# A change to a kernel

A Trainium2 kernel in raw Bass. Each change is traced through the code before it is run; then its result is given, and at the end why.

## The inputs

From the reference program:

~~~python
kernel_name = 'mk_lm_tower_d1_tok_ids1024_r4_34e422'
~~~

The reference program's inputs, by name, type and shape:

~~~text
x: int32 [16, 128]
L0_tok_level_emb: float32 [32, 256]
L0_attn_Wq: float32 [256, 256]
L0_attn_bq: float32 [256]
L0_attn_Wk: float32 [256, 64]
L0_attn_bk: float32 [64]
L0_attn_Wv: float32 [256, 64]
L0_attn_bv: float32 [64]
L0_attn_Wo: float32 [256, 256]
L0_attn_bo: float32 [256]
L0_ffn_W1: float32 [1024, 256]
L0_ffn_b1: float32 [1024]
L0_ffn_W2: float32 [256, 1024]
L0_ffn_b2: float32 [256]
~~~

## The kernel

This version passes the check below. Parts that the changes do not touch are left out, as marked.

~~~python
from contextlib import ExitStack
import concourse.bass as bass
from concourse import mybir
F32 = mybir.dt.float32
F32R = mybir.dt.float32r
BF16 = mybir.dt.bfloat16
I32 = mybir.dt.int32
ALU = mybir.AluOpType
ACT = mybir.ActivationFunctionType
AX_X = mybir.AxisListType.X
P = 128
OPEN_TOKENS = (40, 91, 123)
CLOSE_TOKENS = (41, 93, 125)
EMB_SCALE = 0.15
EPS = 1e-5
ABSENT = -1e30
def level_tower(nc, x, emb, Wq, bq, Wk, bk, Wv, bv, Wo, bo, W1, b1, W2, b2, out):
    B, S = x.shape
    L, D = emb.shape
    KVD = Wk.shape[1]
    HD = 16
    KV = KVD // HD
    G = D // HD // KV
    F = W1.shape[0]
    KC = D // P
    FC = F // P
    BG = P // L
    NG = B // BG
    HALF = NG // 2
    H2 = G // 2
    GB = BG * KV
    RH = HALF * P
    VW = KVD + KV
    SCALE = float(HD) ** -0.5
    assert S == P and L == 32 and D == 2 * P and G == 4 and KV == 4 and NG == 4 and F % P == 0
    ctx = ExitStack()
    with ctx:
        def sb(name, shape, dt=F32):
            return ctx.enter_context(nc.sbuf_tensor(name, shape, dt))
        def sem(name):
            return ctx.enter_context(nc.semaphore(name))
        pswt = [ctx.enter_context(nc.psum_tensor(f"pswt{i}", [P, 512], F32)) for i in range(2)]
        psmisc = [ctx.enter_context(nc.psum_tensor(f"psmisc{i}", [P, 512], F32)) for i in range(2)]
        psg = [ctx.enter_context(nc.psum_tensor(f"psg{i}", [P, 512], F32)) for i in range(NG)]
        tok3 = sb("tok3", [3 * B, S], I32)
        emb1 = sb("emb1", [L, D])
        emb4 = sb("emb4", [P, D])
        wq = sb("wq", [P, KC, D])
        wqh = sb("wqh", [P, KC, 2, P])
        wk1 = sb("wk1", [P, KC, KVD])
        wk = sb("wk", [P, KC, 2, KVD])
        bkc = sb("bkc", [P, 1])
        bq2 = sb("bq2", [2, P])
        wv = sb("wv", [P, KC, KVD])
        bvr = sb("bvr", [1, KVD])
        wo = sb("wo", [P, H2, D])
        bo_bc = sb("bo_bc", [P, D])
        b2_bc = sb("b2_bc", [P, D])
        b1c = sb("b1c", [P, FC])
# ... lines 60 to 66 stand in the diff
        seld = sb("seld", [3 * B, B], BF16)
        sele = sb("sele", [B, P], BF16)
        seln = sb("seln", [P, B], BF16)
        two = sb("two", [2, 2 * L])
        above = sb("above", [B, P])
        gone = sb("gone", [P, P], BF16)
        ones16 = sb("ones16", [B, P], BF16)
        bm = sb("bm", [P, BG])
        km = sb("km", [P, KV])
# ... lines 76 to 82 stand in the diff
        jlev = sb("jlev", [P, P], I32)
        jseq = sb("jseq", [B, P], I32)
        opc = sb("opc", [3 * B, 2])
# ... lines 86 to 88 left out
        rep = sb("rep", [P, P], BF16)
        mhalf = sb("mhalf", [P, 1])
        opened = sb("opened", [3 * B, S])
# ... lines 92 to 98 stand in the diff
        cb = sb("cb", [P, NG, BG], BF16)
        cpos = sb("cpos", [P, B])
        st1 = sb("st1", [L, 6])
        mv1 = sb("mv1", [L, 2])
        ve1 = sb("ve1", [L, 1])
        rs1 = sb("rs1", [L, 1])
        xn1 = sb("xn1", [L, D])
        xT1 = sb("xT1", [P, KC, L])
        xT4 = sb("xT4", [P, KC, BG, L])
# ... lines 108 to 111 left out
        vo = sb("vo", [P, VW])
        voc = sb("voc", [P, B, VW])
        eb = sb("eb", [P, D])
        pmx = sb("pmx", [P, 2, P])
        pmT = sb("pmT", [P, 2, P])
        top = sb("top", [P, 2, P])
        mhi = sb("mhi", [P, P], F32R)
        ms = sb("ms", [P, P], F32R)
        et = sb("et", [P, NG, BG, P])
        rec = sb("rec", [P, NG, GB])
        cn = sb("cn", [P, NG, BG * KVD])
        cT = sb("cT", [P, NG, H2, BG, L])
        hq = sb("hq", [P, NG, D])
        hb = sb("hb", [P, NG, D])
        st2 = sb("st2", [P, NG, 6])
        mv2 = sb("mv2", [P, NG, 2])
        ve2 = sb("ve2", [P, NG])
        rs2 = sb("rs2", [P, NG])
        mr2 = sb("mr2", [P, NG])
# ... lines 131 to 142 stand in the diff
        NH = 2 * FC
        hr = sb("hr", [P, NHR, RH])
        hh = sb("hh", [P, NH, RH], F32R)
        hl = sb("hl", [P, NH, RH], F32R)
        fin = sb("fin", [P, NG, D])
        osb = aw[:].rearrange("p w n -> p (w n)").rearrange("p (g b d) -> p g b d", g=NG, b=BG)
        d_tok, d_emb, d_emb4, d_wq, d_wk, d_wv, d_bq, d_bk, d_bv = (sem("d_" + n) for n in "tok emb emb4 wq wk wv bq bk bv".split())
        d_bo, d_b1, d_b2 = (sem("d_" + n) for n in "bo b1 b2".split())
        d_w1 = [sem(f"d_w1_{i}") for i in range(2)]
        d_w2 = [sem(f"d_w2_{i}") for i in range(2)]
# ... lines 153 to 155 left out
        c_iota = sem("c_iota")
        c_misc = sem("c_misc")
        c_pnum = sem("c_pnum")
        c_ident = sem("c_ident")
# ... lines 160 to 166 left out
        c_sel = sem("c_sel")
        c_bm = sem("c_bm")
        c_mod = sem("c_mod")
        c_rep = sem("c_rep")
# ... lines 171 to 173 left out
        c_row = sem("c_row")
# ... lines 175 to 183 left out
        v_code = sem("v_code")
        v_endx = sem("v_endx")
        p_ends = sem("p_ends")
        v_top = sem("v_top")
# ... lines 188 to 191 left out
        v_cpos = sem("v_cpos")
# ... lines 193 to 195 left out
        g_rs1 = sem("g_rs1")
        v_xn1 = sem("v_xn1")
        p_xT1 = sem("p_xT1")
# ... lines 199 to 205 stand in the diff
        v_ktm = sem("v_ktm")
        v_khi = sem("v_khi")
        v_klo = sem("v_klo")
        a_qhi = sem("a_qhi")
# ... lines 210 to 216 stand in the diff
        a_pmT = sem("a_pmT")
        p_max = sem("p_max")
        a_mhi = sem("a_mhi")
        v_ms = sem("v_ms")
# ... lines 221 to 234 left out
        g_mr2 = sem("g_mr2")
        a_xn2 = sem("a_xn2")
        p_xT2 = sem("p_xT2")
# ... lines 238 to 250 stand in the diff
        v_hh = sem("v_hh")
        v_hl = sem("v_hl")
        p_acc = sem("p_acc")
# ... lines 254 to 260 left out
        def rounded_by_dve(n):
            return sum(m in ROUND_ON_VECTOR for m in range(n + 1))
        block = ctx.enter_context(nc.Block())
# ... lines 264 to 271 stand in the diff
        def _(sp):
            sp.dma_start(emb1[:], emb).then_inc(d_emb, 16)
            sp.dma_start(wk1[:], Wk.rearrange("(c p) n -> p c n", p=P)).then_inc(d_wk, 16)
            sp.dma_start(wq[:], Wq.rearrange("(c p) n -> p c n", p=P)).then_inc(d_wq, 16)
            sp.dma_start(bkc[:], bk.unsqueeze(0).unsqueeze(2).to_broadcast([2, KVD, 1])).then_inc(d_bk, 16)
            sp.dma_start(bq2[:], bq.rearrange("(k a e d) -> a e k d", k=KV, a=2, e=2)).then_inc(d_bq, 16)
            sp.dma_start(wv[:], Wv.rearrange("(c p) n -> p c n", p=P)).then_inc(d_wv, 16)
            sp.dma_start(bvr[:], bv.unsqueeze(0)).then_inc(d_bv, 16)
            for i in range(2):
                c = slice(i * FC // 2, (i + 1) * FC // 2)
                sp.dma_start(w1[:, c, :], w1_rows[:, c, :]).then_inc(d_w1[i], 16)
            for i in range(2):
                sp.dma_start(w2[:, i, :], w2_rows[:, i, :]).then_inc(d_w2[i], 16)
# ... lines 285 to 287 left out
            sp.dma_start(emb4[:], emb.unsqueeze(0).to_broadcast([BG, L, D])).then_inc(d_emb4, 16)
            sp.dma_start(bo_bc[:], bo.unsqueeze(0).to_broadcast([P, D])).then_inc(d_bo, 16)
            sp.dma_start(b1c[:], b1.rearrange("(p j) -> p j", j=FC)).then_inc(d_b1, 16)
            sp.dma_start(b2_bc[:], b2.unsqueeze(0).to_broadcast([P, D])).then_inc(d_b2, 16)
            out_t = out.rearrange("b s d -> s b d")
            for g in range(NG):
                for e in range(2):
# ... lines 295 to 298 left out
                    b0 = g * BG + 2 * e
                    sp.dma_start(out_t[:, b0:b0 + 2, :], osb[:, g, 2 * e:2 * e + 2, :]).then_inc(d_out, 16)
            sp.wait_ge(d_out, 16 * 2 * NG)
        @block.gpsimd
        def _(pool):
            nc.gpsimd.iota(pidx[:], pattern=[[0, 1]], base=0, channel_multiplier=1).then_inc(c_iota, 1)
            nc.gpsimd.iota(ridx[:], pattern=[[-1, P]], base=P, channel_multiplier=1).then_inc(c_iota, 1)
            nc.gpsimd.iota(jdx[:], pattern=[[1, GB]], base=0, channel_multiplier=0).then_inc(c_iota, 1)
# ... lines 307 to 309 left out
            nc.gpsimd.memset(clip[:].rearrange("b (s e) -> b s e", e=2)[:, :, 0:1], float(1 - L)).then_inc(c_clip, 1)
            nc.gpsimd.iota(jseq[:], pattern=[[BG, NG], [0, 2], [1, BG], [0, KV]], base=0, channel_multiplier=0).then_inc(c_iota, 1)
            nc.gpsimd.iota(jlev[:], pattern=[[0, KV], [1, L]], base=0, channel_multiplier=0).then_inc(c_iota, 1)
            nc.gpsimd.memset(ones[:], 1.0).then_inc(c_ones, 1)
# ... lines 314 to 316 left out
            for i in range(2):
                nc.gpsimd.memset(reset[:, i].rearrange("p (k l) -> p k l", l=L)[:, :, i:i + 1], ABSENT).then_inc(c_reset, 1)
            pool.wait_ge(v_ve1, 1)
            pool.wait_ge(c_misc, 1)
# ... lines 321 to 338 stand in the diff
                c = slice(h * HALF, (h + 1) * HALF)
                pool.wait_ge(v_ve2, (h + 1) * HALF)
                nc.gpsimd.tensor_tensor(rs2[:, c], ve2[:, c], mhalf[:].to_broadcast([P, HALF]), ALU.pow).then_inc(g_rs2, 1)
                pool.wait_ge(g_rs2, h + 1)
                for g in gs:
                    nc.gpsimd.tensor_scalar(mr2[:, g:g + 1], mv2[:, g, 0:1], rs2[:, g:g + 1], -1.0, ALU.mult, ALU.mult).then_inc(g_mr2, 1)
                for g in gs:
                    nc.gpsimd.tensor_tensor(hb[:, g, :], hq[:, g, :], b2_bc[:], ALU.add).then_inc(g_hb, 1)
        @block.scalar
        def _(act):
            act.dma_start(tok3[:], x.unsqueeze(0).to_broadcast([3, B, S])).then_inc(d_tok, 16)
            act.wait_ge(v_warm, 2)
            nc.scalar.activation(tiny[0:1, 1:2], tiny[0:1, 0:1], ACT.Exp).then_inc(a_table, 1)
            def q_columns(k):
                return (wqh[:, k].rearrange("p a (e k d) -> p (a e) k d", e=2, k=KV),
                        wq[:, k, :].rearrange("p (k h d) -> p h k d", k=KV, h=G))
            act.wait_ge(d_wk, 16)
            nc.scalar.activation(wk[:], wk1[:].unsqueeze(2).to_broadcast([P, KC, 2, KVD]), ACT.Copy).then_inc(a_wk, 1)
            act.wait_ge(d_wq, 16)
            for k in range(KC):
                nc.scalar.activation(*q_columns(k), ACT.Copy).then_inc(a_wqh, 1)
            act.wait_ge(p_xT1, 1)
            nc.scalar.activation(xT1[:].rearrange("p k l -> p (k l)"), psmisc[0][:, 0:KC * L], ACT.Copy).then_inc(a_xT1, 1)
            def query_hi(i):
                act.wait_ge(p_q, 1)
                c = slice(64 * i, 64 * i + 64)
                nc.scalar.activation(qs[c, :].rearrange("p (a e l) -> p a e l", a=2, e=2)[:, :, i, :],
                                     psg[3][c, 0:2 * L].rearrange("p (a l) -> p a l", a=2), ACT.Copy).then_inc(a_qhi, 1)
            def prefix_out():
                act.wait_ge(p_pmT, 1)
                nc.scalar.activation(pmT[:].rearrange("p v n -> p (v n)"), psmisc[0][:, 0:2 * P], ACT.Copy).then_inc(a_pmT, 1)
# ... lines 370 to 387 stand in the diff
            def ctx_out(g):
                act.wait_ge(p_cT, g + 1)
                nc.scalar.activation(cT[:, g].rearrange("p e b l -> p (e b l)"), psg[g][:, 0:D], ACT.Copy).then_inc(a_cT, 1)
# ... lines 391 to 393 left out
            def x_hi(g):
                act.wait_ge(p_xT2, g + 1)
                nc.scalar.activation(xhi[:, :, g, :], psg[g][:, 0:KC * P].rearrange("p (k n) -> p k n", k=KC),
                                     ACT.Copy).then_inc(a_xhi, 1)
            def hidden(h, j):
                n = h * FC + j
# ... lines 400 to 404 left out
                nc.scalar.activation(hr[:, n % NHR, :], pswt[n % 2][:, 0:RH], ACT.Relu, bias=b1c[:, j:j + 1]).then_inc(a_hr, 1)
                if n not in ROUND_ON_VECTOR:
                    nc.scalar.activation(hh[:, n, :], pswt[n % 2][:, 0:RH], ACT.Relu, bias=b1c[:, j:j + 1]).then_inc(a_hh, 1)
            def result(g):
                for b in range(2):
                    act.wait_ge(p_out, g * BG + b + 1)
                    ins = nc.scalar.activation(osb[:, g, b, :], out_banks(g)[b][:, 0:D], ACT.Copy)
# ... lines 412 to 443 stand in the diff
            hidden(0, 5)
            norm_rows(2)
# ... lines 446 to 455 stand in the diff
            hidden(1, 3)
            result(0)
            hidden(1, 4)
# ... lines 459 to 465 left out
        def _(dve):
# ... lines 467 to 469 left out
            V.memset(opc[:, 0:1], float(OPEN_TOKENS[2])).then_inc(c_opc, 1)
            V.memset(opc[:, 1:2], float(CLOSE_TOKENS[2])).then_inc(c_opc, 1)
# ... lines 472 to 474 left out
            V.memset(opc[0:2 * B, 0:1], float(OPEN_TOKENS[1])).then_inc(c_opc, 1)
            V.memset(opc[0:2 * B, 1:2], float(CLOSE_TOKENS[1])).then_inc(c_opc, 1)
            dve.wait_ge(c_iota, 1)
            V.tensor_scalar(pint[:, 0:1], pidx[:], L - 1, None, ALU.bitwise_and).then_inc(c_mod, 1)
            V.tensor_scalar(pint[:, 1:2], pidx[:], 4, KV - 1, ALU.logical_shift_right, ALU.bitwise_and).then_inc(c_mod, 1)
            V.tensor_scalar(pint[:, 2:3], pidx[:], 5, None, ALU.logical_shift_right).then_inc(c_mod, 1)
            V.tensor_scalar(pint[:, 3:4], pidx[:], GB - 1, None, ALU.bitwise_and).then_inc(c_mod, 1)
            dve.wait_ge(c_opc, 4)
            V.memset(opc[0:B, 0:1], float(OPEN_TOKENS[0])).then_inc(c_opc, 1)
            V.memset(opc[0:B, 1:2], float(CLOSE_TOKENS[0])).then_inc(c_opc, 1)
            dve.wait_ge(c_mod, 4)
            V.tensor_copy(pnum[:], pint[:]).then_inc(c_pnum, 1)
            dve.wait_ge(c_iota, 2)
            V.tensor_scalar(identf[:], ridx[:], float(P), None, ALU.is_equal).then_inc(c_ident, 1)
            dve.wait_ge(c_pnum, 1)
            dve.wait_ge(c_iota, 3)
            V.tensor_scalar(seld[:], jdx[0:3 * B, :], pnum[0:3 * B, 3:4], None, ALU.is_equal).then_inc(c_seld, 1)
            V.tensor_scalar(two[:].rearrange("p (a l) -> p a l", a=2), jdx[0:2, 0:2].unsqueeze(2).to_broadcast([2, 2, L]),
                            pnum[0:2, 0:1], None, ALU.is_equal).then_inc(c_two, 1)
# ... lines 494 to 500 stand in the diff
            dve.wait_ge(d_tok, 16)
            dve.wait_ge(c_opc, 6)
            V.tensor_scalar(opened[:], tok3[:], opc[:, 0:1], None, ALU.is_equal).then_inc(v_cmp, 1)
# ... lines 504 to 507 left out
            V.scalar_tensor_tensor(drop[:].rearrange("b (s e) -> b s e", e=2)[:, :, 0], tok3[:], opc[:, 1:2], opened[:],
                                   ALU.is_equal, ALU.subtract).then_inc(v_drop, 1)
            dve.wait_ge(v_mv1, 1)
            V.tensor_scalar(ve1[:], mv1[:, 1:2], EPS / EMB_SCALE ** 2, None, ALU.add).then_inc(v_ve1, 1)
            V.tensor_scalar(selb[:].rearrange("p (n l) -> p n l", l=L), jdx[0:B, :].unsqueeze(2).to_broadcast([B, GB, L]),
                            pnum[0:B, 0:1], None, ALU.is_equal).then_inc(c_selb, 1)
            dve.wait_ge(c_iota, 4)
            V.tensor_scalar(sele[:], jseq[:], pnum[0:B, 0:1], None, ALU.is_equal).then_inc(c_sele, 1)
            def norm_table():
                dve.wait_ge(g_rs1, 1)
                V.tensor_scalar(xn1[:], emb1[:], mv1[:, 0:1], rs1[:, 0:1], ALU.subtract, ALU.mult).then_inc(v_xn1, 1)
            levels = lev[:].rearrange("b (s e) -> b s e", e=2)[:, :, 1]
            def level_scan():
                dve.wait_ge(p_drop, 1)
                dve.wait_ge(c_clip, 2)
                V.tensor_tensor_scan(lev[:], pswt[1][0:B, 0:2 * S], clip[:], 0.0, ALU.subtract, ALU.max).then_inc(v_lev, 1)
            def level_ends():
                dve.wait_ge(v_lev, 1)
                V.tensor_reduce(ends[:, 0:1], levels, AX_X, ALU.max).then_inc(v_ends, 1)
# ... lines 527 to 540 stand in the diff
                V.tensor_scalar(above[:], jlev[0:B, :], ends[:, 0:1], None, ALU.is_gt).then_inc(v_above, 1)
                dve.wait_ge(v_above, 1)
                dve.wait_ge(v_zero, 2)
                V.scalar_tensor_tensor(gone[0:B, :], jlev[0:B, :], ends[:, 1:2], above[:], ALU.is_lt, ALU.add).then_inc(v_gone, 1)
            def key_blocks():
# ... lines 546 to 548 left out
                V.scalar_tensor_tensor(ktm[:].rearrange("p (k l) -> p k l", k=KV),
                                       psmisc[1][:, 0:L].unsqueeze(1).to_broadcast([P, KV, L]), bkc[:, 0:1],
                                       km[:].unsqueeze(2).to_broadcast([P, KV, L]), ALU.add, ALU.mult).then_inc(v_ktm, 1)
# ... lines 552 to 554 left out
            def key_lo():
                dve.wait_ge(v_khi, 1)
                V.tensor_tensor(klo[:], ktm[:], khi[:].bitcast(F32), ALU.subtract).then_inc(v_klo, 1)
            def query_lo(i):
                c = slice(64 * i, 64 * i + 64)
                o = slice(64 - 64 * i, P - 64 * i)
                dve.wait_ge(a_qhi, i + 1)
                V.tensor_tensor(qs[o, :].rearrange("p (a e l) -> p a e l", a=2, e=2)[:, :, i, :],
                                psg[3][c, 0:2 * L].rearrange("p (a l) -> p a l", a=2),
                                qs[c, :].bitcast(F32).rearrange("p (a e l) -> p a e l", a=2, e=2)[:, :, i, :],
                                ALU.subtract).then_inc(v_qlo, 1)
            def level_onehot(i):
                dve.wait_ge(p_lev, 1)
                V.tensor_scalar(oh[:, 2 * i:2 * i + 2, :].rearrange("p g s -> p (g s)"), pswt[0][:, 256 * i:256 * (i + 1)], pnum[:, 0:1],
                                None, ALU.is_equal).then_inc(v_oh, 1)
            def level_counts(i):
                dve.wait_ge(v_oh, i + 1)
                V.tensor_reduce(cnt[:, 2 * i:2 * i + 2], oh[:, 2 * i:2 * i + 2, :].bitcast(F32), AX_X, ALU.add).then_inc(v_cnt, 1)
            def count_blocks():
# ... lines 574 to 592 stand in the diff
                V.tensor_tensor(vo[:, 0:KVD].rearrange("p (k d) -> p k d", k=KV),
                                pswt[0][:, 0:KVD].rearrange("p (k d) -> p k d", k=KV),
# ... lines 595 to 620 stand in the diff
                V.reciprocal(rec[:, g, :].rearrange("p (b k) -> p b k", b=BG), src[:, :, KVD:VW]).then_inc(v_rec, 1)
            def normalise(g):
                src = psg[g][:, 0:BG * VW].rearrange("p (b v) -> p b v", b=BG)
                dve.wait_ge(v_rec, g + 1)
                V.tensor_tensor(cn[:, g, :].rearrange("p (b k d) -> p b k d", b=BG, k=KV),
                                src[:, :, 0:KVD].rearrange("p b (k d) -> p b k d", k=KV),
                                rec[:, g, :].rearrange("p (b k) -> p b k", b=BG).unsqueeze(3).to_broadcast([P, BG, KV, HD]),
                                ALU.mult).then_inc(v_cn, 1)
            def table_bias():
                dve.wait_ge(d_bo, 16)
                dve.wait_ge(d_emb4, 16)
                V.scalar_tensor_tensor(eb[:], emb4[:], EMB_SCALE, bo_bc[:], ALU.mult, ALU.add).then_inc(v_eb, 1)
            def add_table(g):
# ... lines 634 to 636 left out
                V.tensor_tensor(hq[:, g, :], psg[g][:, 0:D], eb[:], ALU.add).then_inc(v_hq, 1)
# ... lines 638 to 643 left out
            def variance_eps(g):
                dve.wait_ge(v_mv2, g + 1)
                V.tensor_scalar(ve2[:, g:g + 1], mv2[:, g, 1:2], EPS, None, ALU.add).then_inc(v_ve2, 1)
            def x_lo(g):
                dve.wait_ge(a_xhi, g + 1)
                V.tensor_tensor(xlo[:, :, g, :], psg[g][:, 0:KC * P].rearrange("p (k n) -> p k n", k=KC),
                                xhi[:, :, g, :].bitcast(F32), ALU.subtract).then_inc(v_xlo, 1)
            def hidden_lo(h, j):
                n = h * FC + j
# ... lines 653 to 658 left out
                V.tensor_tensor(hl[:, n, :], hr[:, n % NHR, :], hh[:, n, :].bitcast(F32), ALU.subtract).then_inc(v_hl, 1)
            def final(g):
                dve.wait_ge(p_acc, g + 1)
                dve.wait_ge(g_hb, g + 1)
                V.tensor_tensor(fin[:, g, :], psmisc[g % 2][:, 0:D], hb[:, g, :], ALU.add).then_inc(v_fin, 1)
            def result(g):
                for b in range(2, BG):
                    dve.wait_ge(p_out, g * BG + b + 1)
                    ins = V.tensor_copy(osb[:, g, b, :], out_banks(g)[b][:, 0:D])
# ... lines 668 to 673 stand in the diff
            key_blocks()
            key_hi()
            query_lo(0)
            key_lo()
            query_lo(1)
            gone_levels()
# ... lines 680 to 695 stand in the diff
            inverse_sums(0)
            normalise(0)
            inverse_sums(1)
            normalise(1)
            ternary(0, 2)
# ... lines 701 to 709 left out
            ternary(0, 3)
            inverse_sums(2)
            normalise(2)
            x_lo(0)
# ... lines 714 to 721 stand in the diff
            ternary(1, 2)
            ternary(1, 3)
            add_table(2)
# ... lines 725 to 758 left out
        def _(pe):
            mm = nc.tensor.matmul
# ... lines 761 to 766 left out
            def drops():
                pe.wait_ge(v_drop, 1)
                pe.wait_ge(c_seld, 1)
                mm(pswt[1][0:B, 0:2 * S], seld[:], drop[:], start=True, stop=True).then_inc(p_drop, 1)
            def table_t():
                pe.wait_ge(v_xn1, 1)
                pe.wait_ge(c_ident, 1)
                for k in range(KC):
                    ins = nc.tensor.transpose(psmisc[0][:, k * L:(k + 1) * L], xn1[:, k * P:(k + 1) * P], identf[0:L, 0:L])
                ins.then_inc(p_xT1, 1)
            def levels_out():
# ... lines 778 to 780 left out
                for g in range(NG):
                    ins = mm(pswt[0][:, g * S:(g + 1) * S], selb[:, g * P:(g + 1) * P], levels, start=True, stop=True)
                ins.then_inc(p_lev, 1)
            def keys():
                pe.wait_ge(a_xT1, 1)
                pe.wait_ge(a_wk, 1)
                for k in range(KC):
                    ins = mm(psmisc[1][:, 0:L], wk[:, k].rearrange("p r n -> p (r n)"), xT1[:, k, :], start=(k == 0), stop=(k == KC - 1))
                ins.then_inc(p_k, 1)
            def query_bias():
                pe.wait_ge(c_two, 1)
                pe.wait_ge(d_bq, 16)
                mm(psg[3][:, 0:2 * L], bq2[:], two[:], start=True, stop=False, skip_group_check=True)
            def queries():
                pe.wait_ge(a_xT1, 1)
                pe.wait_ge(a_wqh, KC)
                for a in range(2):
                    for k in range(KC):
                        ins = mm(psg[3][:, a * L:(a + 1) * L], wqh[:, k, a, :], xT1[:, k, :], start=False, stop=(k == KC - 1),
# ... lines 800 to 806 stand in the diff
                pe.wait_ge(v_oh, 2)
                pe.wait_ge(d_bv, 16)
                mm(pswt[0][:, 0:KVD], ones[0:1, :], bvr[:], start=True, stop=False)
                pe.wait_ge(d_wv, 16)
                pe.wait_ge(g_xT4, 1)
                for k in range(KC):
                    mm(pswt[0][:, 0:KVD], xT4[:, k].rearrange("p b l -> p (b l)"), wv[:, k, :], start=False, stop=(k == KC - 1))
            def counts():
                pe.wait_ge(v_cb, 1)
                pe.wait_ge(c_rep, 1)
                mm(pswt[0][:, KVD:KVD + B], rep[:], cb[:].rearrange("p g b -> p (g b)"), start=True, stop=True).then_inc(p_cnt, 1)
            def scores():
                pe.wait_ge(v_klo, 1)
                pe.wait_ge(v_qlo, 2)
                mm(psmisc[1][:, 0:P], qs[:], khi[:], start=True, stop=False)
                mm(psmisc[1][:, 0:P], qs[:], klo[:], start=False, stop=True).then_inc(p_s, 1)
            def prefix_t():
                for i in range(2):
                    pe.wait_ge(v_pmx, i + 1)
                    ins = nc.tensor.transpose(psmisc[0][:, i * P:(i + 1) * P], pmx[:, i, :], identf[:])
# ... lines 827 to 838 stand in the diff
                    pe.wait_ge(c_seln, 1)
                    pe.wait_ge(v_gone, 1)
                mm(psg[g][:, :], gone[:], seln[:, g * BG:(g + 1) * BG].unsqueeze(2).to_broadcast([P, BG, P]), start=False, stop=True)
            def less_max():
                pe.wait_ge(v_ms, 1)
                pe.wait_ge(c_sel, 1)
                for b in range(BG):
                    for g in range(NG):
                        q = slice(L * g, L * (g + 1))
                        ins = mm(psg[g][:, b * P:(b + 1) * P], sel[q, b * P:(b + 1) * P], ms[q, :], start=False, stop=True,
# ... lines 849 to 855 stand in the diff
                ins.then_inc(p_ctx, 1)
            def context_t(g):
                pe.wait_ge(v_cn, g + 1)
                dst = psg[g][:, 0:D].rearrange("p (e b l) -> p b e l", e=H2, b=BG)
                for b in range(BG):
                    for a in range(2):
                        q = slice(64 * a, 64 * a + 64)
                        ins = mm(dst[q, b], cn[q, g, b * KVD:(b + 1) * KVD], identf[q, q], start=True, stop=True)
                ins.then_inc(p_cT, 1)
            def out_proj(g):
# ... lines 866 to 869 left out
                for e in range(H2):
                    ins = mm(psg[g][:, 0:D], cT[:, g, e].rearrange("p b l -> p (b l)"), wo[:, e, :], start=(e == 0), stop=(e == H2 - 1))
                ins.then_inc(p_wo, 1)
            def rows_t(g):
                pe.wait_ge(a_xn2, g + 1)
                for k in range(KC):
# ... lines 876 to 919 stand in the diff
                    pe.wait_ge(a_hr, n - 1)
                    if n - 2 not in ROUND_ON_VECTOR:
                        pe.wait_ge(a_hh, rounded_by_act(n - 2))
                for m, part in enumerate((xhi, xlo)):
                    for k in range(KC):
                        ins = mm(pswt[n % 2][:, 0:RH], w1T[:, j, k, :], part[:, k, HALF * h:HALF * (h + 1), :].rearrange("p g n -> p (g n)"),
                                 start=(m == 0 and k == 0), stop=(m == 1 and k == KC - 1))
                ins.then_inc(p_f1, 1)
            def ffn2(j, g):
                n = g // HALF * FC + j
                r = g % HALF
                pe.wait_ge(v_hl, n + 1)
                if j == 0 and g == 1:
# ... lines 933 to 940 stand in the diff
                if j == FC - 1:
                    ins.then_inc(p_acc, 1)
# ... lines 943 to 949 stand in the diff
                    pe.wait_ge(a_hh, rounded_by_act(NH - 1))
                for b in range(BG):
                    if g == NG - 1 and b == 3:
                        pe.wait_ge(a_out, g)
                    elif 1 <= g < NG - 1 and b % 2 == 0:
                        pe.wait_ge((a_out, v_out)[b // 2], g)
                    q = slice(L * b, L * (b + 1))
                    mm(out_banks(g)[b][:, 0:D], oh[q, g, :].bitcast(F32), fin[q, g, :], start=True, stop=True).then_inc(p_out, 1)
            pe.wait_ge(v_warm, 1)
            warm_up(8, psg[0])
            drops()
            table_t()
            query_bias()
            queries()
# ... lines 964 to 993 stand in the diff
            abs_total(1)
            out_proj(2)
# ... lines 996 to 1007 stand in the diff
            ffn1(0, 5)
            ffn2(1, 1)
# ... lines 1010 to 1072 left out
~~~

## The check

Each version is built for the chip and then run in the instruction-level simulator with its race detector on. The run must end, and the outputs must be finite and agree with the reference within bounds. A version can fail by a data race, a semaphore race, a deadlock, NaN or inf, wrong values, a read of memory that it has not written, or a refusal by the build. The simulator fills memory that was never written with NaN and refuses most reads of bytes that still belong to an earlier tile. The race detector takes semaphore waits and drains, with what follows from them, as order. Queue order serves between TensorE's matmuls and transposes, except in the row-tile case below; on another engine it does not order a compute instruction's write after an earlier compute instruction's read, whatever the distance. It also counts as data races, when nothing orders them, two engines on one PSUM bank and 32-partition quadrant, reads included; two matmuls from different row tiles of one tiling mode into one bank and quadrant; and two Pool instructions in which different Q7 cores both read or both write the same 16 partitions, the cores being counted from each operand's start partition. A wait on an engine's compute instruction covers its earlier compute instructions. Most reads of SBUF or PSUM bytes last written under another tensor's name are refused, padding included.

## Change 1, to the kernel above

~~~diff
--- before.py
+++ after.py
@@ -60,7 +60,6 @@
         w1 = sb("w1", [P, FC, D])
         w2 = sb("w2", [P, KC, F])
         identf = sb("identf", [P, P])
-        ident2 = sb("ident2", [P, P], BF16)
         ones = sb("ones", [P, P])
         sel = sb("sel", [P, 512], F32R)
         selb = sb("selb", [B, 512], BF16)
@@ -76,7 +75,6 @@
         pidx = sb("pidx", [P, 1], I32)
         pint = sb("pint", [P, 4], I32)
         pnum = sb("pnum", [P, 4])
-        pm64 = sb("pm64", [P, 1])
         lowrow = sb("lowrow", [P, 1])
         ridx = sb("ridx", [P, P], I32)
         jdx = sb("jdx", [P, GB], I32)
@@ -92,7 +90,7 @@
         drop = sb("drop", [3 * B, 2 * S], BF16)
         clip = sb("clip", [B, 2 * S])
         lev = sb("lev", [B, 2 * S], BF16)
-        ends = sb("ends", [B, 4])
+        ends = sb("ends", [B, 5])
         endx = sb("endx", [B, 2, P], BF16)
         oh = sb("oh", [P, NG, S], F32R)
         cnt = sb("cnt", [P, NG])
@@ -131,12 +129,11 @@
         xn2 = sb("xn2", [P, NG, D])
         xhi = sb("xhi", [P, KC, NG, P], F32R)
         xlo = sb("xlo", [P, KC, NG, P], F32R)
-        asum = sb("asum", [P, 4])
-        gam = sb("gam", [P, 4])
+        asum = sb("asum", [P, 2, FC // 2])
+        gam = sb("gam", [P, 2])
         thr = sb("thr", [P, 2])
         aw = sb("aw", [P, 2, 2048])
         sg = sb("sg", [P, 2, 2048], BF16)
-        tern = sb("tern", [P, 2, 2048], BF16)
         w1T = sb("w1T", [P, FC, KC, P], F32R)
         w2T = sb("w2T", [P, FC, D], F32R)
         NHR = 4
@@ -199,7 +196,7 @@
         a_xT1 = sem("a_xT1")
         a_wk = sem("a_wk")
         a_wqh = sem("a_wqh")
-        g_sgn = sem("g_sgn")
+        a_sgn = sem("a_sgn")
         g_xT4 = sem("g_xT4")
         p_k = sem("p_k")
         p_q = sem("p_q")
@@ -210,7 +207,7 @@
         v_qlo = sem("v_qlo")
         v_vo = sem("v_vo")
         v_eb = sem("v_eb")
-        g_voc = sem("g_voc")
+        v_voc = sem("v_voc")
         p_s = sem("p_s")
         v_pmx = sem("v_pmx")
         p_pmT = sem("p_pmT")
@@ -238,13 +235,11 @@
         a_xhi = sem("a_xhi")
         v_xlo = sem("v_xlo")
         a_abs = sem("a_abs")
-        v_sgn = sem("v_sgn")
         p_gam = [sem(f"p_gam{i}") for i in range(2)]
         v_part = sem("v_part")
         v_thr = sem("v_thr")
         v_tern = sem("v_tern")
-        p_wt = sem("p_wt")
-        a_wt = sem("a_wt")
+        p_raw = sem("p_raw")
         p_f1 = sem("p_f1")
         a_hr = sem("a_hr")
         a_hh = sem("a_hh")
@@ -264,8 +259,8 @@
         w1_rows = W1.rearrange("(p j) d -> p j d", j=FC)
         w2_rows = W2.rearrange("(c p) f -> p c f", p=P)
         wo_rows = Wo.rearrange("(k a e d) n -> a e k d n", k=KV, a=2, e=H2)
-        def halves(w, i):
-            return w1[:, i * FC // 2:(i + 1) * FC // 2, :].rearrange("p j d -> p (j d)") if w == 0 else w2[:, i, :]
+        def raw_bank(u):
+            return (psg[1], psg[2], pswt[1], psmisc[0], pswt[1], psmisc[0], pswt[0], psmisc[0])[u]
         def out_banks(g):
             return psg if g < NG - 1 else [pswt[0], pswt[1], psmisc[0], psg[0]]
         @block.sync
@@ -321,18 +316,6 @@
             nc.gpsimd.tensor_tensor(rs1[:], ve1[:], mhalf[0:L, :], ALU.pow).then_inc(g_rs1, 1)
             pool.wait_ge(a_xT1, 1)
             nc.gpsimd.tensor_copy(xT4[:], xT1[:].unsqueeze(2).to_broadcast([P, KC, BG, L])).then_inc(g_xT4, 1)
-            pool.wait_ge(c_pnum, 1)
-            nc.gpsimd.tensor_scalar(rep[:], jlev[:], pnum[:, 0:1], None, ALU.is_equal).then_inc(c_rep, 1)
-            nc.gpsimd.tensor_scalar(sel[:].rearrange("p (n l) -> p n l", l=L), jdx[:].unsqueeze(2).to_broadcast([P, GB, L]),
-                                    pnum[:, 3:4], -1.0, ALU.is_equal, ALU.mult).then_inc(c_sel, 1)
-            pool.wait_ge(d_w1[0], 16)
-            nc.gpsimd.tensor_scalar(sg[:, 0, 0:1024], halves(0, 0), 0.0, 0.5, ALU.is_ge, ALU.subtract).then_inc(g_sgn, 1)
-            pool.wait_ge(v_vo, 2)
-            pool.wait_ge(v_cpos, 1)
-            for g in range(NG):
-                bs = slice(g * BG, (g + 1) * BG)
-                nc.gpsimd.tensor_tensor(voc[:, bs, :], vo[:].unsqueeze(1).to_broadcast([P, BG, VW]),
-                                        cpos[:, bs].unsqueeze(2).to_broadcast([P, BG, VW]), ALU.mult).then_inc(g_voc, 1)
             pool.wait_ge(d_b2, 16)
             for h in range(NG // HALF):
                 gs = range(h * HALF, (h + 1) * HALF)
@@ -370,18 +353,14 @@
             def max_hi():
                 act.wait_ge(p_max, 1)
                 nc.scalar.activation(mhi[:], psmisc[1][:, 0:P], ACT.Copy).then_inc(a_mhi, 1)
-            def magnitudes(w, i):
-                act.wait_ge((d_w1, d_w2)[w][i], 16)
-                nc.scalar.activation(aw[:, w, i * 1024:(i + 1) * 1024], halves(w, i), ACT.Abs,
-                                     accum_out=asum[:, 2 * w + i:2 * w + i + 1]).then_inc(a_abs, 1)
-            def weights_out(u):
-                act.wait_ge(p_wt, u + 1)
-                src = (pswt, psg)[u // 4][u % 2][:, :]
-                j = 2 * (u % 4)
-                if u < 4:
-                    nc.scalar.activation(w1T[:, j:j + 2, :, :].rearrange("p j k f -> p (j k f)"), src, ACT.Copy).then_inc(a_wt, 1)
-                else:
-                    nc.scalar.activation(w2T[:, j:j + 2, :].rearrange("p j d -> p (j d)"), src, ACT.Copy).then_inc(a_wt, 1)
+            def magnitudes(u):
+                act.wait_ge(p_raw, u + 1)
+                w, i = divmod(u, FC // 2)
+                nc.scalar.activation(aw[:, w, 512 * i:512 * i + 512], raw_bank(u)[:, :], ACT.Abs, accum_out=asum[:, w, i:i + 1]).then_inc(a_abs, 1)
+            def signs(u):
+                act.wait_ge(p_raw, u + 1)
+                w, i = divmod(u, FC // 2)
+                nc.scalar.activation(sg[:, w, 512 * i:512 * i + 512], raw_bank(u)[:, :], ACT.Sign).then_inc(a_sgn, 1)
             def exps(g):
                 act.wait_ge(p_et, 1)
                 nc.scalar.activation(et[:, g].rearrange("p b n -> p (b n)"), psg[g][:, :], ACT.Exp).then_inc(a_exp, 1)
@@ -412,32 +391,38 @@
                 ins.then_inc(a_out, 1)
             query_hi(0)
             query_hi(1)
-            magnitudes(0, 0)
+            magnitudes(0)
+            signs(0)
+            magnitudes(1)
+            signs(1)
             prefix_out()
             max_hi()
-            magnitudes(0, 1)
+            magnitudes(2)
+            signs(2)
+            magnitudes(3)
+            signs(3)
             exps(0)
             exps(1)
             exps(2)
             ctx_out(0)
             exps(3)
             ctx_out(1)
-            weights_out(0)
-            weights_out(1)
-            magnitudes(1, 0)
-            ctx_out(2)
-            weights_out(2)
+            magnitudes(4)
+            signs(4)
+            magnitudes(5)
+            signs(5)
+            magnitudes(6)
+            signs(6)
             norm_rows(0)
             norm_rows(1)
             x_hi(0)
             x_hi(1)
-            weights_out(3)
+            ctx_out(2)
             ctx_out(3)
-            magnitudes(1, 1)
+            magnitudes(7)
+            signs(7)
             hidden(0, 0)
             hidden(0, 1)
-            weights_out(4)
-            weights_out(5)
             hidden(0, 2)
             hidden(0, 3)
             hidden(0, 4)
@@ -446,10 +431,8 @@
             norm_rows(3)
             x_hi(2)
             x_hi(3)
-            weights_out(6)
             hidden(0, 6)
             hidden(0, 7)
-            weights_out(7)
             hidden(1, 0)
             hidden(1, 1)
             hidden(1, 2)
@@ -494,7 +477,6 @@
             V.tensor_scalar(seln[:], jdx[:], pnum[:, 0:1], ABSENT, ALU.is_equal, ALU.mult).then_inc(c_seln, 1)
             V.tensor_scalar(km[:], jdx[:, 0:KV], pnum[:, 1:2], SCALE, ALU.is_equal, ALU.mult).then_inc(c_bm, 1)
             V.tensor_scalar(bm[:], jdx[:, 0:KV], pnum[:, 2:3], None, ALU.is_equal).then_inc(c_bm, 1)
-            V.tensor_scalar(pm64[:], pnum[:, 0:1], -64.0, None, ALU.add).then_inc(c_row, 1)
             V.tensor_scalar(lowrow[:], pnum[:, 0:1], GB - 0.5, -1.0, ALU.is_gt, ALU.mult).then_inc(c_row, 1)
             dve.wait_ge(d_emb, 16)
             V.bn_stats(st1[:], emb1[:]).then_inc(v_st1, 1)
@@ -527,14 +509,15 @@
                 V.tensor_reduce(ends[:, 1:2], levels, AX_X, ALU.min).then_inc(v_ends, 1)
             def end_codes():
                 dve.wait_ge(v_ends, 2)
-                for i in range(2):
-                    V.scalar_tensor_tensor(ends[:, 2 + i:3 + i], ends[:, 1:2], (64.0, -64.0)[i], ends[:, 0:1],
-                                           ALU.mult, ALU.add).then_inc(v_code, 1)
+                V.tensor_scalar(ends[:, 4:5], ends[:, 0:1], 64.0, None, ALU.add).then_inc(v_code, 1)
+                V.scalar_tensor_tensor(ends[:, 2:3], ends[:, 1:2], 64.0, ends[:, 0:1], ALU.mult, ALU.add).then_inc(v_code, 1)
+                dve.wait_ge(v_code, 1)
+                V.scalar_tensor_tensor(ends[:, 3:4], ends[:, 1:2], -64.0, ends[:, 4:5], ALU.mult, ALU.add).then_inc(v_code, 1)
             def end_columns():
                 dve.wait_ge(c_sele, 1)
-                for i in range(2):
-                    dve.wait_ge(v_code, i + 1)
-                    V.tensor_scalar(endx[:, i, :], sele[:], ends[:, 2 + i:3 + i], None, ALU.mult).then_inc(v_endx, 1)
+                dve.wait_ge(v_code, 3)
+                V.tensor_tensor(endx[:], sele[:].unsqueeze(1).to_broadcast([B, 2, P]), ends[:, 2:4].unsqueeze(2).to_broadcast([B, 2, P]),
+                                ALU.mult).then_inc(v_endx, 1)
             def gone_levels():
                 dve.wait_ge(v_ends, 2)
                 dve.wait_ge(c_iota, 5)
@@ -574,19 +557,22 @@
                 dve.wait_ge(v_cnt, 2)
                 V.tensor_tensor(cb[:], cnt[:].unsqueeze(2).to_broadcast([P, NG, BG]),
                                 bm[:].unsqueeze(1).to_broadcast([P, NG, BG]), ALU.mult).then_inc(v_cb, 1)
-            def top_onehot(i):
+            def top_onehot():
                 dve.wait_ge(p_ends, 1)
-                dve.wait_ge(c_row, 1)
-                V.scalar_tensor_tensor(top[:, i, :].rearrange("p (n k) -> p n k", k=KV),
-                                       pswt[1][:, i * P:(i + 1) * P].rearrange("p (n k) -> p n k", k=KV),
-                                       pnum[:, 0:1] if i == 0 else pm64[:, 0:1], bm[:].unsqueeze(1).to_broadcast([P, P // KV, KV]),
+                V.scalar_tensor_tensor(top[:].rearrange("p i (n k) -> p (i n) k", k=KV),
+                                       pswt[1][:, 0:2 * P].rearrange("p (n k) -> p n k", k=KV),
+                                       pnum[:, 0:1], bm[:].unsqueeze(1).to_broadcast([P, 2 * P // KV, KV]),
                                        ALU.is_equal, ALU.mult).then_inc(v_top, 1)
             def prefix_max(i):
                 dve.wait_ge(p_s, 1)
                 dve.wait_ge(c_reset, 3)
                 V.tensor_tensor_scan(pmx[:, i, :], reset[:, i, :], psmisc[1][:, 0:P], ABSENT, ALU.add, ALU.max).then_inc(v_pmx, 1)
-            def identities():
-                V.tensor_scalar(ident2[:], ridx[:], float(P), 2.0, ALU.is_equal, ALU.mult).then_inc(c_ident, 1)
+            def replicas():
+                dve.wait_ge(c_iota, 5)
+                V.tensor_scalar(rep[:], jlev[:], pnum[:, 0:1], None, ALU.is_equal).then_inc(c_rep, 1)
+            def selections():
+                V.tensor_scalar(sel[:].rearrange("p (n l) -> p n l", l=L), jdx[:].unsqueeze(2).to_broadcast([P, GB, L]),
+                                pnum[:, 3:4], -1.0, ALU.is_equal, ALU.mult).then_inc(c_sel, 1)
             def values():
                 dve.wait_ge(p_cnt, 1)
                 V.tensor_copy(cpos[:], pswt[0][:, KVD:KVD + B]).then_inc(v_cpos, 1)
@@ -595,26 +581,27 @@
                                 bm[:].unsqueeze(2).to_broadcast([P, KV, HD]), ALU.mult).then_inc(v_vo, 1)
                 V.tensor_copy(vo[:, KVD:VW], bm[:]).then_inc(v_vo, 1)
             def max_parts():
-                dve.wait_ge(c_row, 2)
+                dve.wait_ge(c_row, 1)
                 dve.wait_ge(a_mhi, 1)
                 V.scalar_tensor_tensor(ms[:], mhi[:].bitcast(F32), lowrow[:, 0:1], psmisc[1][:, 0:P], ALU.mult, ALU.add).then_inc(v_ms, 1)
-            def signs(w, i):
-                dve.wait_ge((d_w1, d_w2)[w][i], 16)
-                V.tensor_scalar(sg[:, w, i * 1024:(i + 1) * 1024], halves(w, i), 0.0, 0.5, ALU.is_ge, ALU.subtract).then_inc(v_sgn, 1)
+            def counted_values(g):
+                bs = slice(g * BG, (g + 1) * BG)
+                if g == 0:
+                    dve.wait_ge(v_vo, 2)
+                    dve.wait_ge(v_cpos, 1)
+                V.tensor_tensor(voc[:, bs, :], vo[:].unsqueeze(1).to_broadcast([P, BG, VW]),
+                                cpos[:, bs].unsqueeze(2).to_broadcast([P, BG, VW]), ALU.mult).then_inc(v_voc, 1)
             def threshold(w):
                 dve.wait_ge(p_gam[w], 1)
-                V.tensor_scalar(gam[:, 2 * w:2 * w + 2], (pswt, psmisc)[w][1][:, 500:502], 0.5 / (D * F), 0.25 * EPS,
-                                ALU.mult, ALU.add).then_inc(v_part, 1)
+                V.tensor_reduce(gam[:, w:w + 1], psmisc[1][:, 496 + 4 * w:500 + 4 * w], AX_X, ALU.add).then_inc(v_part, 1)
                 dve.wait_ge(v_part, w + 1)
-                V.tensor_tensor(thr[:, w:w + 1], gam[:, 2 * w:2 * w + 1], gam[:, 2 * w + 1:2 * w + 2], ALU.add).then_inc(v_thr, 1)
-            def ternary(w, q):
+                V.tensor_scalar(thr[:, w:w + 1], gam[:, w:w + 1], 0.5 / (D * F), 0.5 * EPS, ALU.mult, ALU.add).then_inc(v_thr, 1)
+            def ternary(w, i):
                 dve.wait_ge(v_thr, w + 1)
-                if w == 0 and q < 2:
-                    dve.wait_ge(g_sgn, 1)
-                else:
-                    dve.wait_ge(v_sgn, 2 * w + q // 2)
-                c = slice(512 * q, 512 * q + 512)
-                V.scalar_tensor_tensor(tern[:, w, c], aw[:, w, c], thr[:, w:w + 1], sg[:, w, c], ALU.is_gt, ALU.mult).then_inc(v_tern, 1)
+                dve.wait_ge(a_sgn, w * (FC // 2) + i + 1)
+                c = slice(512 * i, 512 * i + 512)
+                dst = w1T[:, 2 * i:2 * i + 2].rearrange("p j k f -> p (j k f)") if w == 0 else w2T[:, 2 * i:2 * i + 2].rearrange("p j d -> p (j d)")
+                V.scalar_tensor_tensor(dst, aw[:, w, c], thr[:, w:w + 1], sg[:, w, c], ALU.is_gt, ALU.mult).then_inc(v_tern, 1)
             def inverse_sums(g):
                 dve.wait_ge(p_ctx, g + 1)
                 src = psg[g][:, 0:BG * VW].rearrange("p (b v) -> p b v", b=BG)
@@ -668,6 +655,8 @@
                 ins.then_inc(v_out, 1)
             norm_table()
             level_scan()
+            replicas()
+            selections()
             level_ends()
             end_codes()
             end_columns()
@@ -680,16 +669,17 @@
             level_onehot(0)
             prefix_max(0)
             prefix_max(1)
-            top_onehot(0)
-            top_onehot(1)
+            top_onehot()
             level_onehot(1)
             level_counts(0)
             level_counts(1)
             count_blocks()
-            signs(0, 1)
             max_parts()
             values()
-            identities()
+            counted_values(0)
+            counted_values(1)
+            counted_values(2)
+            counted_values(3)
             threshold(0)
             ternary(0, 0)
             ternary(0, 1)
@@ -714,8 +704,6 @@
             x_lo(1)
             inverse_sums(3)
             normalise(3)
-            signs(1, 0)
-            signs(1, 1)
             threshold(1)
             ternary(1, 0)
             ternary(1, 1)
@@ -800,7 +788,7 @@
                                  skip_group_check=True)
                 ins.then_inc(p_q, 1)
             def level_ends():
-                pe.wait_ge(v_endx, 2)
+                pe.wait_ge(v_endx, 1)
                 pe.wait_ge(c_ones, 2)
                 mm(pswt[1][:, 0:2 * P], ones16[:], endx[:].rearrange("p i n -> p (i n)"), start=True, stop=True).then_inc(p_ends, 1)
             def values():
@@ -827,12 +815,15 @@
                 ins.then_inc(p_pmT, 1)
             def maxima():
                 pe.wait_ge(a_pmT, 1)
-                pe.wait_ge(v_top, 2)
+                pe.wait_ge(v_top, 1)
                 for i in range(2):
                     ins = mm(psmisc[1][:, 0:P], top[:, i, :], pmT[:, i, :], start=(i == 0), stop=(i == 1))
                 ins.then_inc(p_max, 1)
             def scores_t(g):
                 rhs = qs[:].unsqueeze(1).to_broadcast([P, BG, P])
+                if g == 1 or g == 2:
+                    pe.wait_ge(a_abs, g)
+                    pe.wait_ge(a_sgn, g)
                 mm(psg[g][:, :], khi[:], rhs, start=True, stop=False)
                 mm(psg[g][:, :], klo[:], rhs, start=False, stop=False)
                 if g == 0:
@@ -849,7 +840,7 @@
                                  skip_group_check=True)
                 ins.then_inc(p_et, 1)
             def context(g):
-                pe.wait_ge(g_voc, g + 1)
+                pe.wait_ge(v_voc, g + 1)
                 pe.wait_ge(a_exp, g + 1)
                 for b in range(BG):
                     ins = mm(psg[g][:, b * VW:(b + 1) * VW], et[:, g, b, :], voc[:, g * BG + b, :], start=True, stop=True)
@@ -876,44 +867,44 @@
                     ins = nc.tensor.transpose(psg[g][:, k * P:(k + 1) * P], xn2[:, g, k * P:(k + 1) * P], identf[:])
                 ins.then_inc(p_xT2, 1)
             def abs_total(w):
-                pe.wait_ge(a_abs, 2 * (w + 1))
+                pe.wait_ge(a_abs, (w + 1) * (FC // 2))
                 if w == 0:
-                    pe.wait_ge(v_top, 2)
+                    pe.wait_ge(v_ms, 1)
                 else:
-                    pe.wait_ge(v_ms, 1)
-                mm((pswt, psmisc)[w][1][:, 500:502], ones[:], asum[:, 2 * w:2 * w + 2], start=True, stop=True).then_inc(p_gam[w], 1)
-            def weights_t(u):
-                w, i = divmod(u, 4)
+                    pe.wait_ge(v_thr, 1)
+                mm(psmisc[1][:, 496 + 4 * w:500 + 4 * w], ones[:], asum[:, w, :], start=True, stop=True).then_inc(p_gam[w], 1)
+            def raw_t(u):
+                w, i = divmod(u, FC // 2)
+                if u == 0:
+                    pe.wait_ge(c_ident, 1)
                 if w == 0:
-                    pe.wait_ge(v_tern, i + 1)
-                    if u == 0:
-                        pe.wait_ge(c_ident, 2)
-                        pe.wait_ge(v_vo, 1)
-                    if u == 1:
-                        pe.wait_ge(v_thr, 1)
-                    if u >= 2:
-                        pe.wait_ge(a_wt, u - 1)
-                elif i < 2:
-                    pe.wait_ge(v_tern, 8)
-                    pe.wait_ge(v_xlo, i + 1)
-                else:
-                    pe.wait_ge(a_wt, u - 1)
+                    pe.wait_ge(d_w1[u // 2], 16)
+                if u == 2:
+                    pe.wait_ge(v_top, 1)
+                elif u == 3:
+                    pe.wait_ge(a_pmT, 1)
+                elif u == 6:
+                    pe.wait_ge(v_cpos, 1)
+                    pe.wait_ge(v_vo, 1)
+                elif u >= 4:
+                    pe.wait_ge(a_abs, u - 1 - u // 7)
+                    pe.wait_ge(a_sgn, u - 1 - u // 7)
+                if w == 1:
+                    pe.wait_ge(d_w2[0], 16)
+                    pe.wait_ge(d_w2[1], 16)
                 for jj in range(2):
                     for k in range(KC):
                         j = 2 * i + jj
-                        if w == 0:
-                            src = tern[:, 0, j * D + k * P:j * D + (k + 1) * P]
-                        else:
-                            src = tern[:, 1, k * F:(k + 1) * F].rearrange("p (f j) -> p j f", j=FC)[:, j]
-                        ins = mm((pswt, psg)[w][u % 2][:, (jj * KC + k) * P:(jj * KC + k + 1) * P], src, ident2[:],
-                                 start=True, stop=True)
-                ins.then_inc(p_wt, 1)
+                        src = w1[:, j, k * P:(k + 1) * P] if w == 0 else w2[:, k, :].rearrange("p (f j) -> p j f", j=FC)[:, j]
+                        ins = nc.tensor.transpose(raw_bank(u)[:, (jj * KC + k) * P:(jj * KC + k + 1) * P], src, identf[:])
+                ins.then_inc(p_raw, 1)
             def ffn1(h, j):
                 n = h * FC + j
                 if n < 2:
-                    pe.wait_ge(a_wt, 3 + n)
-                elif n == 2:
-                    pe.wait_ge(a_wt, 4)
+                    pe.wait_ge(a_abs, 7 - 2 * n)
+                    pe.wait_ge(a_sgn, 7 - 2 * n)
+                if h == 0 and j % 2 == 0:
+                    pe.wait_ge(v_tern, j // 2 + 1)
                 if j == 0:
                     pe.wait_ge(v_xlo, HALF * (h + 1))
                 if n >= 2:
@@ -933,8 +924,11 @@
                     pe.wait_ge(v_thr, 2)
                 if j == 0 and g >= HALF:
                     pe.wait_ge(v_fin, g - HALF + 1)
+                if j == 0 and g == 0:
+                    pe.wait_ge(a_abs, 8)
+                    pe.wait_ge(a_sgn, 8)
                 if g < HALF and j % 2 == 0:
-                    pe.wait_ge(a_wt, 5 + j // 2)
+                    pe.wait_ge(v_tern, FC // 2 + j // 2 + 1)
                 for m, part in enumerate((hh, hl)):
                     ins = mm(psmisc[r][:, 0:D], part[:, n, r * P:(r + 1) * P], w2T[:, j, :],
                              start=(j == 0 and m == 0), stop=(j == FC - 1 and m == 1))
@@ -943,7 +937,6 @@
             def spread(g):
                 pe.wait_ge(v_fin, g + 1)
                 if g == 0:
-                    pe.wait_ge(a_wt, 8)
                     pe.wait_ge(v_xlo, NG)
                 if g == NG - 1:
                     pe.wait_ge(a_hr, NH)
@@ -964,30 +957,34 @@
             keys()
             levels_out()
             level_ends()
+            raw_t(0)
+            raw_t(1)
             scores()
             scores_t(0)
-            scores_t(1)
             prefix_t()
             values()
+            scores_t(1)
+            maxima()
+            raw_t(2)
+            counts()
             scores_t(2)
-            maxima()
             scores_t(3)
-            counts()
+            raw_t(3)
             less_max()
             abs_total(0)
             context(0)
             context(1)
-            weights_t(0)
+            raw_t(4)
+            raw_t(5)
             context_t(0)
             context_t(1)
             out_proj(0)
-            weights_t(1)
+            raw_t(6)
             out_proj(1)
             context(2)
             context(3)
-            weights_t(2)
+            raw_t(7)
             context_t(2)
-            weights_t(3)
             rows_t(0)
             rows_t(1)
             context_t(3)
@@ -996,12 +993,8 @@
             out_proj(3)
             ffn1(0, 0)
             ffn1(0, 1)
-            weights_t(4)
-            weights_t(5)
             ffn1(0, 2)
             ffn1(0, 3)
-            weights_t(6)
-            weights_t(7)
             ffn1(0, 4)
             ffn2(0, 0)
             ffn2(0, 1)
~~~

### Trace

1. The hunks in order.
- ident2, pm64 and tern go. ends grows to 5 columns, asum becomes [P,2,4] and gam [P,2].
- g_sgn, v_sgn, p_wt and a_wt go. a_sgn, p_raw and v_voc arrive.
- `raw_bank(u)` maps u=0..7 to psg1, psg2, pswt1, psmisc0, pswt1, psmisc0, pswt0, psmisc0.
- Pool loses rep, sel, signs and voc. rep, sel and voc go to DVE.
- ACT takes `magnitudes(u)` and `signs(u)` from PSUM, and its order changes.
- DVE: end codes, a merged top_onehot, a threshold by reduce, and ternary straight into w1T/w2T.
- PE: `raw_t` replaces `weights_t`. Waits change in scores_t, abs_total, ffn1, ffn2 and spread, and the issue order changes.

2. End codes. `ends[:,4:5]` is max+64 and column 3 is max+64-64*min, guarded by `wait_ge(v_code, 1)`. Formerly column 3 was max-64*min, compared with pnum-64. The comparison with pnum is equivalent. For min=0 the value is 64..95, for min=1 it is max, and from min=2 up it is negative. bf16 keeps the small values exactly. `end_columns` waits for v_code 3, the total of three increments. v_endx is now 1 and PE waits for 1. This is sound.

3. Merged top_onehot: 2P/4=64 groups of 4 on both sides, in0 from PSUM and in1 bm from SBUF. It issues one v_top increment and every waiter now asks for 1. c_row now totals 1 and max_parts asks for 1.

4. rep and sel on DVE. rep needs jlev, covered by `wait_ge(c_iota, 5)`. sel uses jdx and pnum, waited for earlier on this queue. The increments of c_rep and c_sel remain. counted_values(0) waits for v_vo 2 and v_cpos 1, and `context` waits for v_voc g+1. No gap appears.

5. Threshold. abs_total writes psmisc1 columns 496:500, then 500:504. Total 0 waits for v_ms 1, after which psmisc1's reader is done. Total 1 waits for v_thr 1, after the first reduce. The sum of four parts times 0.5/(D*F) plus 0.5*EPS equals the earlier two-part sum. Sign replaces ±0.5 doubled by ident2. A zero weight never exceeds the threshold, so the ternary values agree.

6. Operands of raw_t. fp32 data with fp32 identf is a transpose into PSUM. Four blocks of 128 columns fill one 512-column bank. The chunks of w1 for u=0,1 are rows 0..3, covered by d_w1[0], and u=2,3 by d_w1[1]. w2 waits for both halves. All sources are written first.

7. Can the order deadlock? ACT: magnitudes(0), signs(0), (1), prefix_out, max_hi, magnitudes(2). PE issues raw_t(0), raw_t(1), prefix_t, maxima, raw_t(2), less_max after raw_t(3). raw_t(3) needs a_pmT 1, given before magnitudes(2). exps follow signs(3), and p_et follows raw_t(3). ctx_out(2) now follows x_hi(1). PE has context_t(2) before rows_t(0) and rows_t(1), and needs v_cn 3, which DVE reaches without ctx_out(2). normalise(3) follows x_lo(1), which needs a_xhi 2. context_t(3) follows rows_t(1). No cycle is found in the printed lines.

8. Early bank reuse. psg1 holds raw 0, and scores_t(1) waits for a_abs 1 and a_sgn 1. psg2 holds raw 1, and scores_t(2) waits for 2 and 2. raw_t(2) goes to pswt1 after v_top 1, the last reader of the end codes. raw_t(3) goes to psmisc0 after a_pmT 1. These close.

9. Late reuse, from `pe.wait_ge(a_abs, u - 1 - u // 7)` and the same for a_sgn. u=4: 3, and pswt1 was last filled by u=2, whose readers bring both counts to 3. Good. u=5: 4, and psmisc0 was filled by u=3, whose readers give 4. Good. u=6 takes its own branch: pswt0 was last read by values, so v_cpos and v_vo close it.

10. u=7: 7-1-1=5. The bank is psmisc0, last filled by raw_t(5). Its readers, magnitudes(5) and signs(5), take the counts from 5 to 6. A count of 5 covers only signs(4), so raw_t(7) may write psmisc0 while ACT still reads raw 5. Does another wait close it?

11. PE waits between raw_t(5) and raw_t(7): context_t(0) and (1) wait for v_cn 1 and 2. DVE's path there is threshold(0), ternary(0,0..3) with a_sgn at most 4, and inverse_sums. raw_t(6) waits for v_cpos and v_vo, both earlier than this. out_proj(0) and (1) have waits in left-out lines. Their input cT[0] and cT[1] comes from ctx_out(0) and (1), which ACT issues before magnitudes(4), so the data need does not reach count 6. context(2) and (3) wait for a_exp 3 and 4 and v_voc, all before magnitudes(4). The d_w2 waits concern the DMAs. Nothing printed implies a_abs 6 or a_sgn 6.

12. The left-out DVE lines between the ternaries and normalise might add waits, but add_table(0) needs p_wo and v_eb, and nothing in that work needs magnitudes(5). PE and ACT therefore touch psmisc0, all four quadrants, unordered. The Trainium skill's PSUM page says that a TensorE write with a ScalarE read on one bank and quadrant is a collision that the chip does not arbitrate.

13. Remaining banks. ffn1(0,0) waits for 7, the reader of pswt0 (u=6). ffn1(0,1) waits for 5, the reader of pswt1 (u=4). ffn2's first use of psmisc0 waits for 8. ffn1 on even j waits for v_tern j//2+1, and ffn2 for 5..8. These numbers match their banks, which sharpens the contrast with u=7's 5.

14. Forecast: the values, shapes and cycles hold. The fault met first is raw_t(7) overwriting psmisc0 against magnitudes(5) and signs(5), one count short. A race detector that works by waits should report it on any schedule.

Verdict before the run: it fails with a data race (chance of passing: 6 in 100).

### Result

The version failed with a data race.

~~~text
PsumBankConflict: PSUM bank conflict (core 0): PE WRITE(psmisc0) and the earlier Activation READ(psmisc0) both use PSUM bank 2, partitions 0-31, and nothing orders them: the earlier instruction is Activation instruction #28 and engine PE is only synchronized with Activation instructions through #26.
Prior Instruction I-180 : ACT Activation wait:S[p_raw]>=6 out=[dt.bfloat16@sg_set+2560:[[4096, 128], [1, 512]]] in=[dt.float32@psmisc0_set:[[512, 128], [1, 512]], 0, 1, 0] func=ActivationFunctionType.Sign  update:S[a_sgn]++1
Current Instruction I-772 :  PE Matmult wait:S[d_w2_1]>=16 out=[dt.float32@psmisc0_set:[[512, 128], [1, 128]]] in=[dt.float32@identf_set:[[128, 128], [1, 128]], dt.float32@w2_set+6:[[2048, 128], [8, 128]]] start_tensor_calc=True stop_tensor_calc=True is_transpose=True tile_size=(128, 128) tile_position=(0, 0) 
~~~

## Trying a fix

Step 10 found it. The read is `signs(5)`, I-180, waiting `p_raw` >= 6 and writing the second tensor's block 1 of `sg`; the write is `raw_t(7)`, I-772, into psmisc0. PE knows ACT only through #26, `signs(4)`; `u // 7` makes 6 into 5.

~~~diff
--- before.py
+++ after.py
@@ -888,6 +888,6 @@
                     pe.wait_ge(v_vo, 1)
                 elif u >= 4:
-                    pe.wait_ge(a_abs, u - 1 - u // 7)
-                    pe.wait_ge(a_sgn, u - 1 - u // 7)
+                    pe.wait_ge(a_abs, u - 1)
+                    pe.wait_ge(a_sgn, u - 1)
                 if w == 1:
                     pe.wait_ge(d_w2[0], 16)
~~~

The counts become 3, 4 and 6 for u = 4, 5 and 7, so both readers of raw 5 end before psmisc0 is refilled. ACT needs only `raw_t(5)` for them, which PE issues earlier, so no cycle arises. The remaining risk is a second fault behind this one: a bank reused in left-out lines, or a weight near the threshold that the changed summing order moves. Chance of passing: 86 in 100.

The patched version passed the check.

The run confirms that counts of 6 on `a_abs` and `a_sgn` give `raw_t(7)` the order it lacked, and that no second fault behind it fails the check; the patched version was not run on a chip. The patch cures the fault. The waits for u=4 and u=5 keep their counts. `raw_t(5)` is not all that ACT needs before the two readers: its queue must first pass `ctx_out(1)`, which needs `context_t(1)`, and PE issues that before `raw_t(7)` too, so the printed lines show no cycle. It gives up only the chance for `raw_t(7)` to start before `magnitudes(5)` and `signs(5)` end, and keeps the whole change.

## Why change 1 failed

The check's rule decides it: two engines on one PSUM bank and quadrant, reads included, must be ordered by waits or drains, or by what follows from them. Before the change no weight block used psmisc0. `weights_t` filled pswt and psg, and `weights_out` read them and counted its reads in `a_wt`; ACT's printed readers of psmisc0 were the copy into `xT1` and `prefix_out`.

The Trainium skill's PSUM page says the chip does not arbitrate a TensorE write against a ScalarE read of one bank and quadrant. If they overlap, it raises PSUM_COLLISION and the reads mostly return wrong data. The missing order would be a real hazard there; whether the two meet in time was not run.

The trace in hindsight. The forecast was right. Steps 10 and 14 decided it, and both hold. One detail of step 11 is false but harmless: DVE reaches v_cn 1 and 2 after ternary(0, 0) and ternary(0, 1) only, since ternary(0, 2) and ternary(0, 3) follow normalise(1), so the ternaries on that path need a_sgn 2 rather than 4. Steps 11 and 12 rested partly on left-out lines of out_proj and DVE. The message settles that doubt, since it shows how far PE was synchronised with ACT. The pass of the patched version bears out, for the simulator, the conclusions on order, values and other bank reuses in steps 2 to 9 and 13.

To carry over. When a change rotates several PSUM banks behind one counter, compute for each fill the last earlier fill of the same bank and compare its readers' count with the wait, together with what the other waits imply, especially where the formula has a term that switches on for one index.
